# A change to a kernel

A Trainium2 kernel in raw Bass. Each change is traced through the code before it is run; then its result is given, and at the end why.

## The inputs

The reference program's inputs, by name, type and shape:

~~~text
L0_attn_x: float32 [16, 256, 128]
L0_attn_w_attn: float32 [128, 384]
L0_attn_b_attn: float32 [384]
L0_attn_w_proj: float32 [128, 128]
L0_attn_b_proj: float32 [128]
L0_ffn_router_w: float32 [128, 8]
L0_ffn_router_b: float32 [8]
L0_ffn_w1: float32 [8, 128, 1024]
L0_ffn_b1: float32 [8, 1024]
L0_ffn_w2: float32 [8, 512, 128]
L0_ffn_b2: float32 [8, 128]
L1_attn_Wq: float32 [128, 128]
L1_attn_Wk: float32 [128, 128]
L1_attn_Wv: float32 [128, 128]
L1_attn_Wo: float32 [128, 128]
L1_attn_gn_weight: float32 [128]
L1_attn_gn_bias: float32 [128]
L1_ffn_wqkv: float32 [2, 128, 1536]
L1_ffn_q_scale: float32 [2, 64]
L1_ffn_k_scale: float32 [2, 64]
L1_ffn_wo: float32 [2, 512, 128]
L1_ffn_ln_g: float32 [2, 128]
L1_ffn_ln_b: float32 [2, 128]
L1_ffn_w1: float32 [2, 128, 682]
L1_ffn_b1: float32 [2, 682]
L1_ffn_w2: float32 [2, 341, 128]
L1_ffn_b2: float32 [2, 128]
~~~

## The kernel

This version passes the check below. Parts that the changes do not touch are left out, as marked.

~~~python
import numpy as np
from contextlib import ExitStack
import concourse.bass as bass
from concourse import mybir
F32 = mybir.dt.float32
BF16 = mybir.dt.bfloat16
ACT = mybir.ActivationFunctionType
ALU = mybir.AluOpType
AX = mybir.AxisListType
P = 128
B, T = 16, 256
N = B * T
MASKED = -1e30
LH, LD, WIN = 8, 64, 64
# ... lines 15 to 23 left out
def ds(start, size):
    return bass.ds(start, size)
def rounds(eng, first, count, tail, body):
    for i in range(first):
        body(i)
    with eng.Fori(first, count) as i:
        body(i)
    for i in range(count, count + tail):
        body(i)
def clear(nc, sems):
    with nc.Block() as block:
        @block.sync
        def _(sp):
            for x in sems:
                sp.sem_clear(x)
def runs(u, total):
    return not isinstance(u, int) or 0 <= u < total
def at_least(u, n):
    return not isinstance(u, int) or u >= n
def local_attention(nc, g, layer):
# ... lines 44 to 46 left out
    with ExitStack() as ctx:
        def sb(name, shape, dt=F32):
            return ctx.enter_context(nc.sbuf_tensor(f"la{g.n}_{name}", shape, dt))
        sems = []
        def sem(name):
            sems.append(ctx.enter_context(nc.semaphore(f"la_{name}")))
            return sems[-1]
# ... lines 54 to 69 left out
        h_ready, proj_ready, sq_ready, v_ready = sem("h_ready"), sem("proj_ready"), sem("sq_ready"), sem("v_ready")
        turned, summed, ss_ready, ln_ready, rn_ready = sem("turned"), sem("summed"), sem("ss_ready"), sem("ln_ready"), sem("rn_ready")
        qk_ready, s1_ready, mx_done, hi_done, mx_ready = sem("qk_ready"), sem("s1_ready"), sem("mx_done"), sem("hi_done"), sem("mx_ready")
        mT_ready, mrow_ready, s2_ready, p_ready = sem("mT_ready"), sem("mrow_ready"), sem("s2_ready"), sem("p_ready")
        ol_ready, rl_done, o_ready, zo_ready, z_ready = sem("ol_ready"), sem("rl_done"), sem("o_ready"), sem("zo_ready"), sem("z_ready")
        h_zero, h_low, mrow_zero = sem("h_zero"), sem("h_low"), sem("mrow_zero")
        ctx.callback(clear, nc, sems)
        block = ctx.enter_context(nc.Block())
        mm = nc.tensor.matmul
        @block.tensor
        def _(pe):
            def body(i):
                for j in range(CH):
# ... lines 83 to 122 left out
                    if runs(u, U):
                        pe.wait_ge(sq_ready, u + 1)
                        pe.wait_ge(turned, u + 1)
                        mm(qk_ps[:, :], g.head64[:, :], sq[:, :], start=True, stop=True).then_inc(ss_ready, 1)
# ... lines 127 to 140 left out
                    if j == CH - 1 and runs(i - 1, B):
                        pe.wait_ge(o_ready, CH * i)
                        pe.wait_ge(turned, CH * i + j if not isinstance(i, int) else min(CH * i + j, U))
# ... lines 144 to 146 left out
                    if runs(s, U):
# ... lines 148 to 153 left out
                        for k in range(2):
                            mm(qk_ps[:, k * T:(k + 1) * T], wq[:, k, j, :], hT[:, 0, :], start=(k == 0), stop=(k == 1), skip_group_check=True)
                        for t in range(2):
                            mm(v_ps[:, t * P:(t + 1) * P], hT[:, 0, t * P:(t + 1) * P], wq[:, 2, j, :], start=(t == 0), stop=(t == 1), skip_group_check=True)
                        if j == CH - 1 and runs(i - 1, B):
                            pe.wait_ge(z_ready, i)
                        for k in range(2):
                            ins = mm(rot_ps[:, k * T:(k + 1) * T], wq[:, 3 + k, j, :], hT[:, 0, :], start=(k == 0), stop=(k == 1), skip_group_check=True)
# ... lines 162 to 164 left out
            rounds(pe, 2, B, 1, body)
        @block.gpsimd
        def _(pool):
# ... lines 168 to 170 left out
            def body(i):
                for j in range(CH):
                    s = CH * i + j
                    u = s - 1
                    if runs(u, U):
# ... lines 176 to 178 left out
                        pool.tensor_tensor(t3[:, :], t1[:, :], t2[:, :], ALU.add).then_inc(summed, 1)
                    if j == 0 and runs(i, B):
                        if at_least(i, 1):
                            pool.wait_ge(proj_ready, CH * i)
                        z = g.z[:, ds(i * T, T)] if not isinstance(i, int) else g.z[:, i * T:(i + 1) * T]
# ... lines 184 to 190 left out
            rounds(pool, 2, B, 1, body)
        @block.scalar
        def _(act):
            act.preload_act_table_set(LN_EXP)
            act.wait_ge(mrow_zero, 1)
            def body(i):
                for j in range(CH):
                    s = CH * i + j
                    u = s - 1
                    if runs(u, U):
# ... lines 201 to 205 left out
                        act.activation(v[:, c, :, :].rearrange("p a b -> p (a b)"), v_ps[:, 0:T], ACT.Copy).then_inc(v_ready, 1)
                    u = s - 3
                    if runs(u, U):
# ... lines 209 to 211 left out
                        act.activation(mrow[0:4, :], m2[0][0:4, 0:P].bitcast(BF16), ACT.Copy).then_inc(mrow_ready, 1)
                    u = s - 1
                    if runs(u, U):
                        act.wait_ge(ss_ready, u + 1)
                        act.activation(lnn[:, :], qk_ps[:, :], ACT.Ln, scale=float(2 ** 20), bias=g.tiny[:, 0:1]).then_inc(ln_ready, 1)
# ... lines 217 to 219 left out
                        act.activation(rn[:, :], lnn[:, :], ACT.Exp, scale=-0.5, bias=g.tiny[:, 1:2]).then_inc(rn_ready, 1)
# ... lines 221 to 226 left out
            rounds(act, 2, B, 1, body)
        @block.vector
        def _(dve):
            def body(i):
                for j in range(CH):
                    s = CH * i + j
                    u = s - 1
                    if runs(u, U):
# ... lines 235 to 237 left out
                        dve.tensor_tensor(t2[:, :], rot_ps[:, :], tab[:, 1, :], ALU.mult)
                        dve.wait_ge(sq_ready, u + 1)
                        dve.tensor_tensor(t1[:, :], qk_ps[:, :], tab[:, 0, :], ALU.mult).then_inc(turned, 1)
                    u = s - 4
                    if runs(u, U):
# ... lines 243 to 248 left out
                        dve.tensor_tensor(oT[:, c, :], ol[:, 0:T], rl[:, :], ALU.mult).then_inc(o_ready, 1)
                    u = s - 2
                    if runs(u, U):
# ... lines 252 to 257 left out
                        dve.tensor_scalar(mp[:, :, 0, :], mx[:, :, :], -1.0, None, ALU.mult).then_inc(hi_done, 1)
                        dve.wait_ge(hi_done, u + 1)
                        dve.scalar_tensor_tensor(mp[:, :, 1, :], mx[:, :, :], -1.0, mp[:, :, 0, :], ALU.mult, ALU.subtract).then_inc(mx_ready, 1)
                    u = s - 1
                    if runs(u, U):
# ... lines 263 to 267 left out
                        dve.scalar_tensor_tensor(qk[:, c, :], rn[:, :], 1e12, t3[:, :], ALU.min, ALU.mult).then_inc(qk_ready, 1)
                    if j == CH - 1 and runs(i - 1, B):
                        dve.wait_ge(zo_ready, i)
                        b = i - 1
                        z = g.z[:, ds(b * T, T)] if not isinstance(i, int) else g.z[:, b * T:(b + 1) * T]
                        dve.tensor_tensor(z, rot_ps[:, 0:T], z, ALU.add).then_inc(z_ready, 1)
            rounds(dve, 2, B, 1, body)
def constants():
# ... lines 276 to 281 left out
    f["ones"] = np.ones((P, P), np.float32)
    f["tiny"] = np.tile(np.array([1e-18, 10 * np.log(2.0), EPS, 0], np.float32), (P, 1))
    pos = np.arange(T, dtype=np.float32)
    half = np.arange(0, LD, 2, dtype=np.float32)
    inv = (1.0 / np.float32(10000.0) ** (half / np.float32(LD))).astype(np.float32)
    ang = (pos[:, None] * inv[None]).astype(np.float32).astype(np.float64)
    base = ((half + 0.4 * LD) / (1.4 * LD)).astype(np.float64)
# ... lines 289 to 294 left out
    f["l1_base"] = np.stack([np.concatenate([c * x * 8.0, c / x], 1), np.concatenate([s * x * 8.0, s / x], 1)], 1)
# ... lines 296 to 300 left out
    f["l0_tab"] = np.stack([np.concatenate([c * r8, c], 1), np.concatenate([s * r8, s], 1)], 1)
    c, s = np.cos(ang8)[:, d8 % 4].T, np.sin(ang8)[:, d8 % 4].T * np.where(d8 < 4, -1.0, 1.0)[:, None]
    gam = 1.0 - 2.0 ** (-5.0 - (ch // SD)[:, None])
    up, down = gam ** pos[None].astype(np.float64) * r8, gam ** -pos[None].astype(np.float64)
    f["r1_tab"] = np.stack([np.concatenate([c * up, c * down], 1), np.concatenate([s * up, s * down], 1)], 1)
    f["ones_j"] = np.broadcast_to(np.arange(32)[None, None] // SD == np.arange(4)[None, :, None], (P, 4, 32))
    f["head_center"] = eye - (ch[:, None] // SD == ch[None] // SD) / SD
    f["head_mean"] = (ch[:, None] // SD == ch[None] // SD) / SD
# ... lines 309 to 315 stand in the diff
    f["tri_01"] = np.concatenate([seen, full], 1)
    b["tri_k"] = (1 - seen) * MASKED
    b["tri_q"] = (1 - seen.T) * MASKED
    spread = np.zeros((P, 2, 2, 4, P))
    for which, parts in enumerate(((0, 0, 1, 1), (0, 1, 0, 1))):
        for q in range(4):
            for j in range(4):
                for r, part in enumerate(parts):
# ... lines 324 to 327 left out
    f["block_of"] = np.tile(np.arange(BLOCKS), (P, 1))
# ... lines 329 to 341 left out
    f = {k: np.ascontiguousarray(v.reshape(P, -1), np.float32) for k, v in f.items()}
    b = {k: v.reshape(P, -1) for k, v in b.items()}
    return f, b
def layer_norm(nc, g, src, dst, center, mean, shift=False, gain=None, bias=None, load=None):
# ... lines 346 to 349 left out
    with ExitStack() as ctx:
        g.n += 1
        def sb(name, shape, dt=F32):
            return ctx.enter_context(nc.sbuf_tensor(f"ln{g.n}_{name}", shape, dt))
        sems = []
        def sem(name):
            sems.append(ctx.enter_context(nc.semaphore(f"ln_{name}")))
            return sems[-1]
# ... lines 358 to 362 left out
        h_zero, h_low, h_ready, c_ready, sq_ready = sem("h_zero"), sem("h_low"), sem("h_ready"), sem("c_ready"), sem("sq_ready")
        var_ready, ln_ready, r_ready, normed_ready, done = sem("var_ready"), sem("ln_ready"), sem("r_ready"), sem("normed_ready"), sem("done")
        ctx.callback(clear, nc, sems)
        block = ctx.enter_context(nc.Block())
        cb, vb = g.bank[0:NB], g.bank[NB:2 * NB]
        @block.sync
        def _(sp):
            if load is not None:
                sp.dma_start(load[0], load[1]).then_inc(load[2], 16)
                sp.wait_ge(load[2], 16)
# ... lines 373 to 404 left out
        def _(act):
            act.preload_act_table_set(LN_EXP)
            for s in range(U + LAG):
# ... lines 408 to 413 left out
                if u >= 0:
# ... lines 415 to 417 left out
                    act.activation(lnv[:, u % 2, :], vb[u % NB], ACT.Ln, bias=g.tiny[:, 2:3]).then_inc(ln_ready, 1)
# ... lines 419 to 423 left out
        def _(dve):
            for u in range(U):
# ... lines 426 to 429 left out
                dve.tensor_tensor(out, cb[u % NB], rstd[:, u % NB, :], ALU.mult).then_inc(normed_ready, 1)
                if gain is not None:
                    dve.wait_ge(normed_ready, u + 1)
                    dve.tensor_scalar(part(dst, u), normed[:, u % 2, :], gain, bias, ALU.mult, ALU.add).then_inc(done, 1)
def gated_ffn(nc, g, layer, last):
# ... lines 435 to 437 left out
    w1, b1, w2, b2 = g.l1_w1[layer], g.l1_b1[layer], g.l1_w2[layer], g.l1_b2[layer]
    with ExitStack() as ctx:
        g.n += 1
        def sb(name, shape, dt=F32):
            return ctx.enter_context(nc.sbuf_tensor(f"ff{g.n}_{name}", shape, dt))
        sems = []
        def sem(name):
            sems.append(ctx.enter_context(nc.semaphore(f"ff_{name}")))
            return sems[-1]
        gl = sb("gl", [P, NC, W])
        y = sb("y", [P, 2, NC, W])
        up_ready, gl_ready, y_ready, down_ready, z_ready, x_ready = (sem(x) for x in ("up_ready", "gl_ready", "y_ready", "down_ready", "z_ready", "x_ready"))
        ctx.callback(clear, nc, sems)
        block = ctx.enter_context(nc.Block())
        def part(x, s):
            return x[:, ds(s * W, W)] if not isinstance(s, int) else x[:, s * W:(s + 1) * W]
        @block.tensor
        def _(pe):
            def body(i):
                for j in range(2):
                    s = 2 * i + j
                    if runs(s, U):
                        for c, (c0, n) in enumerate(HCH):
                            if at_least(s, 1):
                                pe.wait_ge(y_ready, NC * (s - 1) + c + 1)
                            for half in range(2):
                                ins = nc.tensor.matmul(g.bank[2 * c + half][0:n], w1[:, half * HID + c0:half * HID + c0 + n], part(g.hn, s), start=True, stop=True)
                            ins.then_inc(up_ready, 1)
                    u = s - 1
                    if runs(u, U):
                        pe.wait_ge(y_ready, NC * (u + 1))
                        if at_least(u, 2):
                            pe.wait_ge(z_ready, u - 1)
                        for c, (c0, n) in enumerate(HCH):
                            ins = nc.tensor.matmul(g.bank[6 + (1 - j)], w2[0:n, c, :], y[0:n, 1 - j, c, :], start=(c == 0), stop=(c == NC - 1))
                        ins.then_inc(down_ready, 1)
            rounds(pe, 2, U // 2, 1, body)
        @block.scalar
        def _(act):
            def body(i):
                for j in range(2):
                    s = 2 * i + j
                    if runs(s, U):
                        for c, (c0, n) in enumerate(HCH):
                            act.wait_ge(up_ready, NC * s + c + 1)
                            act.activation(gl[0:n, c, :], g.bank[2 * c + 1][0:n], ACT.Gelu, bias=b1[0:n, NC + c:NC + c + 1]).then_inc(gl_ready, 1)
            rounds(act, 1, U // 2, 0, body)
        @block.vector
        def _(dve):
            def body(i):
                for j in range(2):
                    s = 2 * i + j
                    if runs(s, U):
                        for c, (c0, n) in enumerate(HCH):
                            dve.wait_ge(gl_ready, NC * s + c + 1)
                            if c == 0 and at_least(s, 2):
                                dve.wait_ge(down_ready, s - 1)
                            dve.scalar_tensor_tensor(y[0:n, j, c, :], g.bank[2 * c][0:n], b1[0:n, c:c + 1], gl[0:n, c, :], ALU.add, ALU.mult).then_inc(y_ready, 1)
                    u = s - 1
                    if runs(u, U):
                        dve.wait_ge(down_ready, u + 1)
                        dve.scalar_tensor_tensor(part(g.z, u), g.bank[6 + (1 - j)], b2, part(g.z, u), ALU.add, ALU.add).then_inc(z_ready, 1)
                        if last:
                            dve.wait_ge(z_ready, u + 1)
                            dve.scalar_tensor_tensor(part(g.x, u), part(g.z, u), 0.5, part(g.x, u), ALU.mult, ALU.add).then_inc(x_ready, 1)
            rounds(dve, 2, U // 2, 1, body)
def project_residual(nc, g, w, bias):
    W = 2 * T
    U = N // W
    with ExitStack() as ctx:
        g.n += 1
        sems = [ctx.enter_context(nc.semaphore(f"pj_{x}")) for x in ("out_ready", "x_ready")]
        out_ready, x_ready = sems
# ... lines 511 to 515 left out
        def _(pe):
            def body(i):
                for j in range(2):
# ... lines 519 to 521 left out
                    nc.tensor.matmul(g.bank[j], w, part(g.hn, s), start=True, stop=True).then_inc(out_ready, 1)
            rounds(pe, 1, U // 2, 0, body)
        @block.vector
        def _(dve):
            def body(i):
                for j in range(2):
                    s = 2 * i + j
                    dve.wait_ge(out_ready, s + 1)
                    if bias is None:
                        dve.tensor_tensor(part(g.x, s), g.bank[j], part(g.x, s), ALU.add).then_inc(x_ready, 1)
                    else:
                        dve.scalar_tensor_tensor(part(g.x, s), g.bank[j], bias, part(g.x, s), ALU.add, ALU.add).then_inc(x_ready, 1)
# ... lines 534 to 538 left out
def small_head_attention(nc, g, w, tab, qkv_bias, softmax):
# ... lines 540 to 544 left out
    with ExitStack() as ctx:
        g.n += 1
        def sb(name, shape, dt=F32):
            return ctx.enter_context(nc.sbuf_tensor(f"sa{g.n}_{name}", shape, dt))
        sems = []
        def sem(name):
            sems.append(ctx.enter_context(nc.semaphore(f"sa_{name}")))
            return sems[-1]
# ... lines 553 to 567 left out
        (h_ready, v_zero, proj_ready, v_ready, turned, qk_ready, hi_ready, lo_ready, rows_ps, rows_act, rows_dve,
         s1_ready, mx_done, hi_done, mx_ready, mT_ready, mrow_ready, s2_ready, p_ready, pv_ready, rl_done, o_ready, out_ready) = (sem(x) for x in names)
        ctx.callback(clear, nc, sems)
        block = ctx.enter_context(nc.Block())
        mm = nc.tensor.matmul
# ... lines 573 to 586 left out
        def _(pe):
# ... lines 588 to 616 left out
            def body(i):
                for s, b, k, e in steps(i):
# ... lines 619 to 645 left out
                    if e % 2 and runs(u, U):
# ... lines 647 to 653 left out
                        for part in range(2 if softmax else 1):
                            for q0, col, n, kt in ((0, 0, T, 0), (P, T, P, 1)):
                                for q in range(4):
                                    cs = slice(32 * q, 32 * q + 32)
# ... lines 658 to 692 left out
        def _(pool):
# ... lines 694 to 696 left out
            def body(i):
                for k in range(2):
# ... lines 699 to 706 left out
                    pool.tensor_tensor(qk[:, :], t1[:, :], t2[:, :], ALU.add).then_inc(qk_ready, 1)
                    pool.wait_ge(qk_ready, b + 1)
            rounds(pool, 1, B // 2, 0, body)
        def rows_out(eng, copy, b, k, q, bank, ready):
            half = q // 2
            eng.wait_ge(rows_ps, 4 * b + 2 * half + q % 2 + 1)
            if at_least(b, 2):
                eng.wait_ge(s2_ready, EACH * (b - 1))
            copy(qks[:, k, q, :], bank[:, :]).then_inc(ready, 1)
        @block.scalar
        def _(act):
# ... lines 718 to 729 left out
            def high(b):
# ... lines 731 to 733 left out
                act.activation(hi[:, :], qk[:, :], ACT.Copy).then_inc(hi_ready, 1)
            def copy(dst, src):
                return act.activation(dst, src, ACT.Copy)
            def body(i):
                for s, b, k, e in steps(i):
                    u = s - 1
                    if softmax and runs(u, U):
# ... lines 741 to 744 left out
                        act.activation(mrow[0:4, :], mT, ACT.Copy).then_inc(mrow_ready, 1)
# ... lines 746 to 757 left out
                    if e == 2 and runs(b - 1, B):
                        if softmax:
                            act.wait_ge(o_ready, b)
                            act.activation(tokens(g.hn, b - 1), o[:, :], ACT.Identity, bias=qkv_bias[:, 2:3]).then_inc(out_ready, 1)
                        else:
                            act.wait_ge(pv_ready, 4 * b)
                            act.activation(tokens(g.hn, b - 1), ol[:, 0:T], ACT.Copy).then_inc(o_ready, 1)
# ... lines 765 to 770 left out
        def _(dve):
            def turn(b):
# ... lines 773 to 775 left out
                for n in range(2):
                    cs = slice(n * T, (n + 1) * T)
                    if qkv_bias is None:
                        dve.tensor_tensor(t1[:, cs], qk_ps[:, cs], tab[:, 0, cs], ALU.mult)
                        ins = dve.tensor_tensor(t2[:, cs], rot_ps[:, cs], tab[:, 1, cs], ALU.mult)
                    else:
                        dve.scalar_tensor_tensor(t1[:, cs], qk_ps[:, cs], qkv_bias[:, n:n + 1], tab[:, 0, cs], ALU.add, ALU.mult)
                        ins = dve.scalar_tensor_tensor(t2[:, cs], rot_ps[:, cs], qkv_bias[:, 3 + n:4 + n], tab[:, 1, cs], ALU.add, ALU.mult)
                ins.then_inc(turned, 1)
            def low(b):
# ... lines 786 to 788 left out
                dve.tensor_tensor(lo[:, :], qk[:, :], hi[:, :].bitcast(F32), ALU.subtract).then_inc(lo_ready, 1)
            def copy(dst, src):
                return dve.tensor_copy(dst, src)
            def body(i):
                for s, b, k, e in steps(i):
                    if softmax and runs(s, U):
# ... lines 795 to 800 left out
                        dve.tensor_scalar(mp[:, :, 0, :], mx[:, :, :], -1.0, None, ALU.mult).then_inc(hi_done, 1)
                        dve.wait_ge(hi_done, s + 1)
                        dve.scalar_tensor_tensor(mp[:, :, 1, :], mx[:, :, :], -1.0, mp[:, :, 0, :], ALU.mult, ALU.subtract).then_inc(mx_ready, 1)
                    if not softmax and runs(s, U):
# ... lines 805 to 808 left out
                        dve.tensor_tensor(pr[:, e % 4, :, 0:T], src[:, :, 0:T], g.tri_01[:, 0:T].unsqueeze(1).to_broadcast([P, 2, T]), ALU.mult)
                        dve.tensor_tensor(pr[:, e % 4, :, T:TRI], src[:, :, T + P:2 * T], g.tri_01[:, 0:P].unsqueeze(1).to_broadcast([P, 2, P]), ALU.mult).then_inc(p_ready, 1)
                    if e == 1 and runs(b + 1, B):
                        turn(b + 1)
                    if softmax and e == 2 and runs(b - 1, B):
# ... lines 814 to 816 left out
                        if at_least(b, 2):
                            dve.wait_ge(out_ready, b - 1)
                        dve.tensor_tensor(o[:, :], ol[:, 0:T], rl[:, :], ALU.mult).then_inc(o_ready, 1)
# ... lines 820 to 827 left out
            rounds(dve, 1, B // 2 - 1, 2, body)
EX, FH = 8, 512
TILES = N // P
BLOCKS = TILES + EX
def route(nc, g, turn):
    with ExitStack() as ctx:
        g.n += 1
        def sb(name, shape, dt=F32):
            return ctx.enter_context(nc.sbuf_tensor(f"ro{g.n}_{name}", shape, dt))
        sems = []
        def sem(name):
            sems.append(ctx.enter_context(nc.semaphore(f"ro_{name}")))
            return sems[-1]
        I32 = mybir.dt.int32
        logit = sb("logit", [P, TILES, EX])
        score = sb("score", [P, TILES, EX])
        onehot = sb("onehot", [P, TILES, EX])
        run = [sb(f"run{k}", [P, TILES, EX]) for k in range(2)]
        top = sb("top", [P, TILES])
        top2 = sb("top2", [P, TILES])
        full = sb("full", [P, EX])
        full_i = sb("full_i", [P, EX], I32)
        ends = [sb(f"ends{k}", [P, EX]) for k in range(2)]
        first = sb("first", [P, EX])
        total = sb("total", [P, TILES, EX])
        pos = sb("pos", [P, TILES])
        owner = sb("owner", [P, BLOCKS, EX])
        owned = sb("owned", [P, BLOCKS])
        xt = g.z[:, :].rearrange("p (t c) -> p t c", t=TILES)
        logits_ready, onehot_ready, counts_ready, xt_ps, xt_ready, place_ready, step = (sem(x) for x in (
            "logits_ready", "onehot_ready", "counts_ready", "xt_ps", "xt_ready", "place_ready", "step"))
        ctx.callback(clear, nc, sems)
        block = ctx.enter_context(nc.Block())
        lg_ps = g.bank[0][:, 0:TILES * EX].rearrange("p (t e) -> p t e", e=EX)
        pre_ps = g.bank[1][:, 0:TILES * EX].rearrange("p (t e) -> p t e", e=EX)
        cnt_ps = g.bank[2][:, 0:TILES * EX].rearrange("p (t e) -> p t e", e=EX)
        @block.tensor
        def _(pe):
            for t in range(TILES):
                ins = nc.tensor.matmul(lg_ps[:, t, :], g.hn[:, t * P:(t + 1) * P], g.router_w, start=(t == 0), stop=(t == TILES - 1), skip_group_check=True)
            ins.then_inc(logits_ready, 1)
            def turn_tokens(q):
                if q >= 4:
                    pe.wait_ge(xt_ready, q - 3)
                for k in range(4):
                    t = 4 * q + k
                    ins = nc.tensor.transpose(g.bank[3 + q % 4][:, k * P:(k + 1) * P], g.hn[:, t * P:(t + 1) * P], g.ident32)
# ... lines 875 to 878 left out
            nc.tensor.matmul(g.bank[1][:, 0:TILES * EX], g.before, onehot[:, :, :].rearrange("p t e -> p (t e)"), start=True, stop=True)
            nc.tensor.matmul(g.bank[2][:, 0:TILES * EX], g.ones, onehot[:, :, :].rearrange("p t e -> p (t e)"), start=True, stop=True).then_inc(counts_ready, 1)
# ... lines 881 to 883 left out
        def _(act):
            for q in range(TILES // 4):
                act.wait_ge(xt_ps, q + 1)
                act.activation(xt[:, 4 * q:4 * q + 4, :].rearrange("p t c -> p (t c)"), g.bank[3 + q % 4], ACT.Copy).then_inc(xt_ready, 1)
        @block.vector
        def _(dve):
# ... lines 890 to 894 left out
            each = lambda x, n=TILES: x.unsqueeze(1).to_broadcast([P, n, EX])
            one = lambda x, n=TILES: x.unsqueeze(2).to_broadcast([P, n, EX])
            dve.wait_ge(logits_ready, 1)
            link(dve.tensor_tensor(logit[:, :, :], lg_ps, each(g.router_b), ALU.add))
            link(dve.reduce_max(top[:, :], logit[:, :, :], AX.X))
            link(dve.tensor_tensor(score[:, :, :], logit[:, :, :], one(top[:, :]), ALU.is_equal))
            link(dve.tensor_tensor(score[:, :, :], score[:, :, :], each(g.down8), ALU.mult))
# ... lines 902 to 907 left out
            while k < TILES:
                dve.tensor_copy(run[1 - cur][:, 0:k, :], run[cur][:, 0:k, :])
                link(dve.tensor_tensor(run[1 - cur][:, k:, :], run[cur][:, k:, :], run[cur][:, 0:TILES - k, :], ALU.add))
                cur, k = 1 - cur, 2 * k
            inc = run[cur]
            link(dve.tensor_scalar(full[:, :], inc[:, TILES - 1, :], float(P - 1), None, ALU.add))
# ... lines 914 to 918 left out
            while k < EX:
                dve.tensor_copy(ends[1 - e][:, 0:k], ends[e][:, 0:k])
                link(dve.tensor_tensor(ends[1 - e][:, k:], ends[e][:, k:], ends[e][:, 0:EX - k], ALU.add))
                e, k = 1 - e, 2 * k
            end = ends[e]
            link(dve.tensor_tensor(first[:, :], end[:, :], full[:, :], ALU.subtract))
            link(dve.tensor_scalar(first[:, :], first[:, :], float(P), None, ALU.mult))
            link(dve.tensor_tensor(total[:, :, :], pre_ps, inc[:, :, :], ALU.add))
            link(dve.tensor_tensor(total[:, :, :], total[:, :, :], each(first[:, :]), ALU.add))
            link(dve.tensor_tensor(total[:, :, :], total[:, :, :], cnt_ps, ALU.subtract))
            link(dve.tensor_tensor(total[:, :, :], total[:, :, :], onehot[:, :, :], ALU.mult))
            link(dve.reduce_sum(pos[:, :], total[:, :, :], AX.X))
            dve.tensor_copy(g.place[:, :], pos[:, :])
            link(dve.tensor_tensor(owner[:, :, :], one(g.block_of, BLOCKS), each(end[:, :], BLOCKS), ALU.is_ge))
            link(dve.reduce_sum(owned[:, :], owner[:, :, :], AX.X))
            link(dve.tensor_scalar(owned[:, :], owned[:, :], float(EX - 1), None, ALU.min))
            dve.tensor_copy(g.block_expert[:, :], owned[:, :]).then_inc(place_ready, 1)
        @block.gpsimd
        def _(pool):
            pool.wait_ge(place_ready, 1)
            for t in range(TILES):
                pool.wait_ge(xt_ready, t // 4 + 1)
                pool.indirect_dma_start(out=g.sorted_x, out_offset=bass.IndirectOffsetOnAxis(ap=g.place[:, t:t + 1], axis=0),
                                        in_=xt[:, t, :], in_offset=None).then_inc(g.sent, 16)
# ... lines 943 to 948 stand in the diff
            return ctx.enter_context(nc.sbuf_tensor(f"ex{g.n}_{name}", shape, dt))
        sems = []
        def sem(name):
            sems.append(ctx.enter_context(nc.semaphore(f"ex_{name}")))
            return sems[-1]
        xb = sb("xb", [P, 2, P])
# ... lines 955 to 973 stand in the diff
                for k in range(2):
                    s = 2 * i + k
                    if runs(s, BLOCKS):
# ... lines 977 to 993 stand in the diff
                    if runs(s, BLOCKS):
                        pe.wait_ge(xb_ready[k], 16 * (i + 1))
                        if at_least(s, 1):
                            pe.wait_ge(xT_ready, s)
# ... lines 998 to 1031 stand in the diff
                for k in range(2):
                    s = 2 * i + k
# ... lines 1034 to 1054 stand in the diff
            rounds(act, 2, BLOCKS // 2, 2, body)
        @block.vector
        def _(dve):
# ... lines 1058 to 1076 stand in the diff
        yt = g.z[:, :].rearrange("p (t c) -> p t c", t=TILES)
        turned, x_ready = (ctx.enter_context(nc.semaphore(f"co_{x}")) for x in ("turned", "x_ready"))
        sems = [turned, x_ready]
        ctx.callback(clear, nc, sems)
        block = ctx.enter_context(nc.Block())
        @block.gpsimd
        def _(pool):
# ... lines 1084 to 1087 left out
        def _(pe):
            for q in range(TILES // 4):
                pe.wait_ge(g.fetched[q], 64 * turn)
                if q >= 2:
                    pe.wait_ge(x_ready, q - 1)
                for k in range(4):
                    ins = nc.tensor.transpose(g.bank[q % 2][:, k * P:(k + 1) * P], yt[:, 4 * q + k, :], g.ident32)
                ins.then_inc(turned, 1)
        @block.vector
        def _(dve):
            for q in range(TILES // 4):
# ... lines 1099 to 1107 stand in the diff
    out, at = {}, 0
    for name, n in sizes.items():
        out[name] = t[:, at:at + n]
        at += n
    return out
def sizes(names):
    return {k: WEIGHTS[k] for k in names}
COMMON = tuple(k for k in WEIGHTS if k not in EARLY + LATE)
def program(nc, x_in, common_in, early_in, late_in, const_in, const16_in, x_out, phases=None):
    f, b = constants()
    f, b = ({k: v.shape[1] for k, v in c.items()} for c in (f, b))
    with ExitStack() as ctx:
        def sb(name, shape, dt=F32):
            return ctx.enter_context(nc.sbuf_tensor(name, shape, dt))
        cf, cb, wt = sb("cf", [P, sum(f.values())]), sb("cb", [P, sum(b.values())], BF16), sb("wt", [P, sum(sizes(COMMON).values())])
        n_early, n_late = (sum(sizes(x).values()) for x in (EARLY, LATE))
        big = sb("big", [P, max(n_early, n_late)])
        c32, c16 = split_columns(cf, f), split_columns(cb, b)
        w = {**split_columns(wt, sizes(COMMON)), **split_columns(big, sizes(EARLY)), **split_columns(big, sizes(LATE))}
# ... lines 1127 to 1130 left out
        g.ones = c32["ones"]
# ... lines 1132 to 1134 left out
        g.r1_tab = c32["r1_tab"]
        g.ones_j = c32["ones_j"]
        g.head_center = c32["head_center"]
        g.head_mean = c32["head_mean"]
        g.before = c32["before"]
        g.ident32 = c32["ident32"]
        g.tri_01 = c32["tri_01"]
# ... lines 1142 to 1148 stand in the diff
        g.band_q = c16["band_q"]
        g.band_k = c16["band_k"]
        g.pick2 = c16["pick2"]
        g.router_w = w["router_w"]
        g.router_b = w["router_b"]
        g.l0_w1 = w["l0_w1"]
# ... lines 1155 to 1161 stand in the diff
        g.r1_wo = w["r1_wo"]
        g.r1_gain = w["r1_gain"]
        g.r1_bias = w["r1_bias"]
        g.l1_w = w["l1_w"]
        g.l1_wo = w["l1_wo"]
        g.l1_s = w["l1_s"]
        g.l1_gain = w["l1_gain"]
# ... lines 1169 to 1173 left out
        psum = ctx.enter_context(nc.psum_tensor("psum", [P, 8, 512], F32))
        g.bank = [psum[:, k, :] for k in range(8)]
        g.bank_pair3, g.bank_pair5 = psum[:, 3:5, :], psum[:, 5:7, :]
        g.x, g.z, g.hn = sb("x", [P, N]), sb("z", [P, N]), sb("hn", [P, N])
        g.place, g.block_expert = sb("place", [P, TILES], mybir.dt.uint32), sb("block_expert", [P, BLOCKS], mybir.dt.int32)
# ... lines 1179 to 1185 left out
        g.l1_wo = [g.l1_wo[:, l * CH * P:(l + 1) * CH * P].rearrange("p (c k) -> p c k", c=CH) for l in range(2)]
        g.l1_tab = [tabs[:, l].rearrange("p a q n -> p a (q n)") for l in range(2)]
        g.l1_w1 = [g.l1_w1[:, l * 2 * HID:(l + 1) * 2 * HID] for l in range(2)]
        g.l1_b1 = [g.l1_b1[:, l * 6:(l + 1) * 6] for l in range(2)]
        g.l1_w2 = [g.l1_w2[:, l * 3 * P:(l + 1) * 3 * P].rearrange("p (c k) -> p c k", c=3) for l in range(2)]
        g.l1_b2 = [g.l1_b2[:, l:l + 1] for l in range(2)]
        g.sorted_x = nc.dram_tensor("sorted_x", (BLOCKS * P, P), F32, kind="Internal").ap()
# ... lines 1193 to 1204 stand in the diff
                sp.dma_start(g.x[:, :], x_in).then_inc(loaded, 16)
                sp.dma_start(cf[:, :], const_in).then_inc(loaded, 16)
                sp.dma_start(cb[:, :], const16_in).then_inc(loaded, 16)
                sp.dma_start(wt[:, :], common_in).then_inc(loaded, 16)
                sp.dma_start(big[:, 0:n_early], early_in).then_inc(loaded, 16)
# ... lines 1210 to 1219 stand in the diff
            def _(dve):
                dve.memset(g.z[:, :], 0.0).then_inc(zeroed, 1)
                dve.wait_ge(loaded, 80)
                for l in range(2):
                    for a in range(2):
                        for q in range(2):
                            n = l * 4 + a * 2 + q
                            ins = dve.tensor_scalar(tabs[:, l, a, q, :], base[:, a, q * T:(q + 1) * T], g.l1_s[:, n:n + 1], None, ALU.mult)
# ... lines 1228 to 1241 stand in the diff
        g.late_there, g.late_loaded = False, ctx.enter_context(nc.semaphore("late_loaded"))
        def moe():
            g.moe_turns += 1
            layer_norm(nc, g, g.x, g.hn, g.center, g.mean)
            route(nc, g, g.moe_turns)
            experts(nc, g)
            collect(nc, g, g.moe_turns)
# ... lines 1249 to 1252 left out
        def l1_ffn():
# ... lines 1254 to 1256 left out
            for l in range(2):
                local_attention(nc, g, l)
                layer_norm(nc, g, g.z, g.hn, g.center, g.mean, shift=True, gain=g.l1_gain[:, l:l + 1], bias=g.l1_bias[:, l:l + 1])
                gated_ffn(nc, g, l, l == 1)
        def l1_attn():
            layer_norm(nc, g, g.x, g.hn, g.center, g.mean)
            small_head_attention(nc, g, w5(g.r1_w), r1_tab, None, False)
            layer_norm(nc, g, g.hn, g.hn, g.head_center, g.head_mean, gain=g.r1_gain, bias=g.r1_bias)
# ... lines 1265 to 1269 left out
        stored = ctx.enter_context(nc.semaphore("out_stored"))
        with nc.Block() as block:
            @block.sync
            def _(sp):
                sp.dma_start(x_out, g.x[:, :]).then_inc(stored, 16)
                sp.wait_ge(stored, 16)
def lay_out(x):
    a = {k: np.asarray(v) for k, v in x.items()}
    w = {}
# ... lines 1279 to 1287 stand in the diff
    wa, ba = a["L0_attn_w_attn"], a["L0_attn_b_attn"]
    q, k, v = wa[:, 0:P], wa[:, P:2 * P], wa[:, 2 * P:]
    w["l0_w"] = np.stack([q, k, v, q[:, swap2], k[:, swap2]], 1)
    bq, bk, bv = ba[0:P], ba[P:2 * P], ba[2 * P:]
    w["l0_qkv_b"] = np.stack([bq, bk, bv, bq[swap2], bk[swap2]], 1)
    w["l0_wp"], w["l0_bp"] = a["L0_attn_w_proj"], a["L0_attn_b_proj"][:, None]
    q, k, v = a["L1_attn_Wq"].T, a["L1_attn_Wk"].T, a["L1_attn_Wv"].T
# ... lines 1295 to 1298 left out
    swap = np.arange(inner).reshape(-1, 2, LD // 2)[:, ::-1].reshape(-1)
    wl, ws = [], []
    for l in range(2):
        q, k, v = (a["L1_ffn_wqkv"][l][:, n * inner:(n + 1) * inner] for n in range(3))
        wl.append(np.stack([m.reshape(P, CH, P) for m in (q, k, v, q[:, swap], k[:, swap])], 1).reshape(P, -1))
        for order in (ch % LD, swap[ch] % LD):
            ws += [a["L1_ffn_q_scale"][l][order], a["L1_ffn_k_scale"][l][order]]
    w["l1_w"], w["l1_s"] = np.concatenate(wl, 1), np.stack(ws, 1)
    w["l1_wo"] = a["L1_ffn_wo"].reshape(2, CH, P, P).transpose(2, 0, 1, 3)
    w["l1_gain"], w["l1_bias"] = cols(a["L1_ffn_ln_g"]), cols(a["L1_ffn_ln_b"])
    w["l1_w1"] = a["L1_ffn_w1"].transpose(1, 0, 2)
    b1 = np.zeros((P, 2, 6), np.float32)
    w2 = np.zeros((P, 2, 3, P), np.float32)
    for l in range(2):
        for c, (c0, n) in enumerate(HCH):
            b1[:n, l, c] = a["L1_ffn_b1"][l][c0:c0 + n]
            b1[:n, l, 3 + c] = a["L1_ffn_b1"][l][HID + c0:HID + c0 + n]
            w2[:n, l, c] = a["L1_ffn_w2"][l][c0:c0 + n]
    w["l1_b1"], w["l1_w2"], w["l1_b2"] = b1, w2, cols(a["L1_ffn_b2"])
    out = {"x_t": np.ascontiguousarray(a["L0_attn_x"].reshape(N, P).T)}
    for name, keys in (("common", COMMON), ("early", EARLY), ("late", LATE)):
        out[name] = np.ascontiguousarray(np.concatenate([w[k].reshape(P, -1) for k in keys], 1))
    return out
def kernel(**inputs):
# ... lines 1323 to 1327 left out
    arrays = {**lay_out(inputs), "const": np.concatenate(list(f.values()), 1),
              "const16": np.concatenate(list(b.values()), 1).astype(ml_dtypes.bfloat16)}
# ... lines 1330 to 1333 left out
    return np.ascontiguousarray(np.asarray(got).T).reshape(B, T, P)
~~~

## The check

Each version is built for the chip and then run in the instruction-level simulator with its race detector on. The run must end, and the outputs must be finite and agree with the reference within bounds. A version can fail by a data race, a semaphore race, a deadlock, NaN or inf, wrong values, a read of memory that it has not written, or a refusal by the build. The simulator fills memory that was never written with NaN and refuses most reads of bytes that still belong to an earlier tile.

## Change 1, to the kernel above

~~~diff
--- before.py
+++ after.py
@@ -309,7 +309,6 @@
     f["before"] = (ch[:, None] < ch[None]).astype(np.float32)
     b = {}
     b["ident"] = eye
-    b["ones16"] = np.ones((P, P))
     f["ident32"] = eye
     seen = np.triu(np.ones((P, P)))
     full = np.ones((P, P))
@@ -943,6 +942,7 @@
             pool.wait_ge(g.sent, 16 * TILES * turn)
 def experts(nc, g):
     WC = FH // P
+    SPAN = 2 * FH + 2 * WC
     with ExitStack() as ctx:
         g.n += 1
         def sb(name, shape, dt=F32):
@@ -955,19 +955,20 @@
         xT = sb("xT", [P, 2, P])
         sg = sb("sg", [P, 2, FH])
         y = sb("y", [P, 2, FH])
-        yT = sb("yT", [P, 2, FH])
         out = sb("out", [P, 2, P])
         xb_ready = [sem(f"xb_ready{k}") for k in range(2)]
         stored = [sem(f"stored{k}") for k in range(2)]
-        names = ("xT_ps", "xT_ready", "up_ready", "sg_ready", "y_ready", "yT_ps", "yT_ready", "down_ready", "out_ready")
-        xT_ps, xT_ready, up_ready, sg_ready, y_ready, yT_ps, yT_ready, down_ready, out_ready = (sem(x) for x in names)
+        names = ("xT_ps", "xT_ready", "staged", "g_ready", "a_ready", "sg_ready", "y_ready", "down_ready", "out_ready")
+        xT_ps, xT_ready, staged, g_ready, a_ready, sg_ready, y_ready, down_ready, out_ready = (sem(x) for x in names)
         ctx.callback(clear, nc, sems)
         block = ctx.enter_context(nc.Block())
-        b1_rows = g.z[0:3, 0:EX * FH].bitcast(BF16)
-        rowed = sem("rowed")
+        ws = [g.z[:, k * SPAN:(k + 1) * SPAN] for k in range(2)]
         a_ps, g_ps, down_ps = (g.bank[1], g.bank[3]), (g.bank[2], g.bank[4]), (g.bank[6], g.bank[7])
         def rows(x, s):
             return x[ds(s * P, P), :] if not isinstance(s, int) else x[s * P:(s + 1) * P, :]
+        def expert_of(eng, u):
+            at = slice(u, u + 1) if isinstance(u, int) else ds(u, 1)
+            return eng.value_load(g.block_expert[0:1, at], min_val=0, max_val=EX - 1)
         @block.sync
         def _(sp):
             def body(i):
@@ -977,17 +978,17 @@
                         if at_least(s, 2):
                             sp.wait_ge(xT_ps, s - 1)
                         sp.dma_start(xb[:, k, :], rows(g.sorted_x, s)).then_inc(xb_ready[k], 16)
-            for k in range(3):
-                sp.dma_start(b1_rows[k:k + 1, :], g.b1_parts[:, k, :]).then_inc(rowed, 16)
             rounds(sp, 2, BLOCKS // 2, 0, body)
             for k in range(2):
                 sp.wait_ge(stored[k], 16 * (BLOCKS // 2))
         @block.tensor
         def _(pe):
             mm = nc.tensor.matmul
-            def expert_of(u):
-                at = slice(u, u + 1) if isinstance(u, int) else ds(u, 1)
-                return pe.value_load(g.block_expert[0:1, at], min_val=0, max_val=EX - 1)
+            def up(bank, m, first):
+                for c in range(WC):
+                    ins = mm(bank[:, c * P:(c + 1) * P], ws[m][:, first + c * P:first + (c + 1) * P], xT[:, m, :],
+                             start=(c == 0), stop=(c == WC - 1), skip_group_check=True)
+                return ins
             def body(i):
                 for k in range(2):
                     s = 2 * i + k
@@ -998,34 +999,26 @@
                         nc.tensor.transpose(g.bank[0][:, 0:P], xb[:, k, :], g.ident32).then_inc(xT_ps, 1)
                     u, m = s - 1, 1 - k
                     if runs(u, BLOCKS):
-                        e = expert_of(u)
+                        pe.wait_ge(staged, u + 1)
                         pe.wait_ge(xT_ready, u + 1)
                         if at_least(u, 2):
-                            pe.wait_ge(y_ready, u - 1)
-                        for half, bank in ((1, g_ps[m]), (0, a_ps[m])):
-                            mm(bank, g.ones16[0:3, :], b1_rows[:, ds(e * (2 * FH) + half * FH, FH)], start=True, stop=False, skip_group_check=True)
-                            ins = mm(bank, xT[:, m, :], g.l0_w1[:, ds(e * (2 * FH) + half * FH, FH)], start=False, stop=True, skip_group_check=True)
-                        ins.then_inc(up_ready, 1)
-                    u, m = s - 3, 1 - k
+                            pe.wait_ge(sg_ready, u - 1)
+                        up(g_ps[m], m, FH).then_inc(g_ready, 1)
+                    u, m = s - 2, k
                     if runs(u, BLOCKS):
-                        e = expert_of(u)
-                        pe.wait_ge(yT_ready, u + 1)
+                        e = expert_of(pe, u)
+                        pe.wait_ge(y_ready, u + 1)
                         if at_least(u, 2):
                             pe.wait_ge(out_ready, u - 1)
-                        mm(down_ps[m][:, 0:P], g.ones16[0:3, :], g.b2_rows[:, ds(e * P, P)], start=True, stop=False, skip_group_check=True)
                         for c in range(WC):
-                            ins = mm(down_ps[m][:, 0:P], yT[:, m, c * P:(c + 1) * P], g.l0_w2[:, ds(e * FH + c * P, P)], start=False, stop=(c == WC - 1), skip_group_check=True)
+                            ins = mm(down_ps[m][:, 0:P], y[:, m, c * P:(c + 1) * P], g.l0_w2[:, ds(e * FH + c * P, P)], start=(c == 0), stop=(c == WC - 1))
                         ins.then_inc(down_ready, 1)
-                    u, m = s - 2, k
+                    u, m = s - 1, 1 - k
                     if runs(u, BLOCKS):
-                        pe.wait_ge(y_ready, u + 1)
-                        if at_least(u, 1):
-                            pe.wait_ge(yT_ready, u)
-                        for c in range(WC):
-                            ins = nc.tensor.transpose(g.bank[5][:, c * P:(c + 1) * P], y[:, m, c * P:(c + 1) * P], g.ident32)
-                        ins.then_inc(yT_ps, 1)
-            pe.wait_ge(rowed, 48)
-            rounds(pe, 2, BLOCKS // 2, 2, body)
+                        if at_least(u, 2):
+                            pe.wait_ge(y_ready, u - 1)
+                        up(a_ps[m], m, 0).then_inc(a_ready, 1)
+            rounds(pe, 2, BLOCKS // 2, 1, body)
         @block.scalar
         def _(act):
             def body(i):
@@ -1034,21 +1027,18 @@
                     if runs(s, BLOCKS):
                         act.wait_ge(xT_ps, s + 1)
                         if at_least(s, 2):
-                            act.wait_ge(up_ready, s - 1)
+                            act.wait_ge(a_ready, s - 1)
                         act.activation(xT[:, k, :], g.bank[0][:, 0:P], ACT.Copy).then_inc(xT_ready, 1)
                     u, m = s - 1, 1 - k
                     if runs(u, BLOCKS):
-                        act.wait_ge(up_ready, u + 1)
+                        act.wait_ge(g_ready, u + 1)
                         if at_least(u, 2):
                             act.wait_ge(y_ready, u - 1)
-                        act.activation(sg[:, m, :], g_ps[m], ACT.Sigmoid).then_inc(sg_ready, 1)
-                    u, m = s - 2, k
-                    if runs(u, BLOCKS):
-                        act.wait_ge(yT_ps, u + 1)
-                        if at_least(u, 2):
-                            act.wait_ge(down_ready, u - 1)
-                        act.activation(yT[:, m, :], g.bank[5], ACT.Copy).then_inc(yT_ready, 1)
-                    u, m = s - 4, k
+                        for c in range(WC):
+                            at = 2 * FH + WC + c
+                            ins = act.activation(sg[:, m, c * P:(c + 1) * P], g_ps[m][:, c * P:(c + 1) * P], ACT.Sigmoid, bias=ws[m][:, at:at + 1])
+                        ins.then_inc(sg_ready, 1)
+                    u, m = s - 3, 1 - k
                     if runs(u, BLOCKS):
                         act.wait_ge(out_ready, u + 1)
                         act.dma_start(rows(g.sorted_y, u), out[:, m, :]).then_inc(stored[m], 16)
@@ -1058,19 +1048,29 @@
             def body(i):
                 for k in range(2):
                     s = 2 * i + k
+                    if runs(s, BLOCKS):
+                        e = expert_of(dve, s)
+                        if at_least(s, 2):
+                            dve.wait_ge(y_ready, s - 1)
+                        dve.tensor_copy(ws[k], g.l0_w1[:, ds(e * SPAN, SPAN)]).then_inc(staged, 1)
+                    u, m = s - 2, k
+                    if runs(u, BLOCKS):
+                        e = expert_of(dve, u)
+                        dve.wait_ge(down_ready, u + 1)
+                        if at_least(u, 2):
+                            dve.wait_ge(stored[m], 16 * (i - 2 + 1))
+                        dve.tensor_tensor(out[:, m, :], down_ps[m][:, 0:P], g.l0_b2[:, ds(e * P, P)], ALU.add).then_inc(out_ready, 1)
                     u, m = s - 1, 1 - k
                     if runs(u, BLOCKS):
                         dve.wait_ge(sg_ready, u + 1)
+                        dve.wait_ge(a_ready, u + 1)
                         if at_least(u, 2):
-                            dve.wait_ge(yT_ps, u - 1)
-                        dve.tensor_tensor(y[:, m, :], a_ps[m], sg[:, m, :], ALU.mult).then_inc(y_ready, 1)
-                    u, m = s - 3, 1 - k
-                    if runs(u, BLOCKS):
-                        dve.wait_ge(down_ready, u + 1)
-                        if at_least(u, 2):
-                            dve.wait_ge(stored[m], 16 * (i - 2 + k))
-                        dve.tensor_copy(out[:, m, :], down_ps[m][:, 0:P]).then_inc(out_ready, 1)
-            rounds(dve, 3, BLOCKS // 2, 2, body)
+                            dve.wait_ge(down_ready, u - 1)
+                        for c in range(WC):
+                            cs = slice(c * P, (c + 1) * P)
+                            ins = dve.scalar_tensor_tensor(y[:, m, cs], a_ps[m][:, cs], ws[m][:, 2 * FH + c:2 * FH + c + 1], sg[:, m, cs], ALU.add, ALU.mult)
+                        ins.then_inc(y_ready, 1)
+            rounds(dve, 2, BLOCKS // 2, 1, body)
 def collect(nc, g, turn):
     with ExitStack() as ctx:
         g.n += 1
@@ -1099,9 +1099,9 @@
                 dve.wait_ge(turned, q + 1)
                 x = g.x[:, q * 4 * P:(q + 1) * 4 * P]
                 dve.scalar_tensor_tensor(x, g.bank[q % 2], 0.5, x, ALU.mult, ALU.add).then_inc(x_ready, 1)
-EARLY = ("l0_w1", "l0_w2")
+EARLY = ("l0_w1", "l0_w2", "l0_b2")
 LATE = ("l1_w", "l1_wo", "l1_w1", "l1_w2")
-WEIGHTS = dict(router_w=EX, router_b=EX, l0_w1=EX * 2 * FH, l0_w2=EX * FH, l0_b=EX * (2 * FH + P) // P,
+WEIGHTS = dict(router_w=EX, router_b=EX, l0_w1=EX * (2 * FH + 2 * FH // P), l0_w2=EX * FH, l0_b2=EX * P,
                l0_w=5 * P, l0_qkv_b=5, l0_wp=P, l0_bp=1, r1_w=5 * P, r1_wo=P, r1_gain=1, r1_bias=1,
                l1_w=2 * 5 * CH * P, l1_wo=2 * CH * P, l1_s=2 * 4, l1_gain=2, l1_bias=2, l1_w1=2 * 2 * HID, l1_b1=2 * 6, l1_w2=2 * 3 * P, l1_b2=2)
 def split_columns(t, sizes):
@@ -1142,7 +1142,6 @@
         g.down8 = c32["down8"]
         g.block_of = c32["block_of"]
         g.ident = c16["ident"]
-        g.ones16 = c16["ones16"]
         g.tri_k = c16["tri_k"]
         g.tri_q = c16["tri_q"]
         g.spread16 = c16["spread16"]
@@ -1155,7 +1154,7 @@
         g.l0_w2 = w["l0_w2"]
         g.l0_w = w["l0_w"]
         g.l0_qkv_b = w["l0_qkv_b"]
-        g.l0_b = w["l0_b"]
+        g.l0_b2 = w["l0_b2"]
         g.l0_wp = w["l0_wp"]
         g.l0_bp = w["l0_bp"]
         g.r1_w = w["r1_w"]
@@ -1193,12 +1192,7 @@
         g.sorted_y = nc.dram_tensor("sorted_y", (BLOCKS * P, P), F32, kind="Internal").ap()
         spread = sb("spread", [P, 2 * 2 * 4 * P], F32R)
         g.spread = spread[:, :].rearrange("p (w x q n) -> p w x q n", w=2, x=2, q=4)
-        NB1, NB2 = EX * 2 * FH // P, EX
-        parts = sb("bias_parts", [P, 3, NB1 + NB2], BF16)
-        rest = sb("bias_rest", [P, 2, NB1 + NB2])
-        g.b2_rows = sb("b2_rows", [3, EX * P], BF16)[:, :]
-        g.b1_parts = parts[:, :, 0:NB1]
-        loaded, zeroed, cleared, tabled, parted, rowed = (ctx.enter_context(nc.semaphore(x)) for x in ("loaded", "zeroed", "cleared", "tabled", "parted", "rowed"))
+        loaded, zeroed, cleared, tabled = (ctx.enter_context(nc.semaphore(x)) for x in ("loaded", "zeroed", "cleared", "tabled"))
         with nc.Block() as block:
             @block.sync
             def _(sp):
@@ -1210,10 +1204,6 @@
                 sp.wait_ge(zeroed, 1)
                 sp.dma_start(g.sorted_x.rearrange("(p n) c -> p (n c)", p=P)[:, 0:N], g.z[:, :]).then_inc(cleared, 16)
                 sp.dma_start(g.sorted_x.rearrange("(p n) c -> p (n c)", p=P)[:, N:], g.z[:, 0:BLOCKS * P - N]).then_inc(cleared, 16)
-                sp.wait_ge(parted, 5)
-                for k in range(3):
-                    sp.dma_start(g.b2_rows[k:k + 1, :], parts[:, k, NB1:]).then_inc(rowed, 16)
-                sp.wait_ge(rowed, 48)
                 sp.wait_ge(loaded, 80)
                 sp.wait_ge(cleared, 32)
             @block.vector
@@ -1228,14 +1218,6 @@
                 ins.then_inc(tabled, 1)
                 dve.wait_ge(tabled, 1)
                 dve.tensor_copy(spread[:, :], g.spread16)
-                left = g.l0_b
-                for k in range(3):
-                    dve.tensor_copy(parts[:, k, :], left).then_inc(parted, 1)
-                    if k < 2:
-                        dve.wait_ge(parted, 2 * k + 1)
-                        dve.tensor_tensor(rest[:, k, :], left, parts[:, k, :], ALU.subtract).then_inc(parted, 1)
-                        dve.wait_ge(parted, 2 * k + 2)
-                        left = rest[:, k, :]
         g.sent = ctx.enter_context(nc.semaphore("sent"))
         g.fetched = [ctx.enter_context(nc.semaphore(f"fetched{q}")) for q in range(TILES // 4)]
         g.moe_turns = 0
@@ -1279,9 +1261,10 @@
     rows = lambda v: np.broadcast_to(np.asarray(v).reshape(1, -1), (P, np.asarray(v).size))
     cols = lambda v: np.ascontiguousarray(np.asarray(v).reshape(-1, P).T)
     w["router_w"], w["router_b"] = a["L0_ffn_router_w"], rows(a["L0_ffn_router_b"])
-    w["l0_w1"] = a["L0_ffn_w1"].transpose(1, 0, 2)
+    b1 = a["L0_ffn_b1"].reshape(EX, 2 * FH // P, P).transpose(2, 0, 1)
+    w["l0_w1"] = np.concatenate([a["L0_ffn_w1"].transpose(1, 0, 2), b1], 2)
     w["l0_w2"] = a["L0_ffn_w2"].reshape(EX, FH // P, P, P).transpose(2, 0, 1, 3)
-    w["l0_b"] = np.concatenate([a["L0_ffn_b1"].reshape(P, -1), a["L0_ffn_b2"].reshape(P, -1)], 1)
+    w["l0_b2"] = rows(a["L0_ffn_b2"])
     ch = np.arange(P)
     swap2 = ch ^ 1
     swap4 = ch ^ 4
~~~

### Trace

1. The hunks, in order.
- `constants`: drops `b["ones16"]`.
- `experts`: adds `SPAN = 1032`, drops `yT`, and replaces the semaphores `up_ready, yT_ps, yT_ready` with `staged, g_ready, a_ready`. `ws` is two slices of `g.z`. `expert_of` takes an engine.
- SP: drops the bias row loads.
- PE: order per step is transpose(s), gate(s-1), down(s-2), value half(s-1); tail 1.
- ACT: copy(s), four sigmoids for s-1, store s-3.
- DVE: stage(s), out(s-2), y(s-1); first 2, tail 1.
- `EARLY`/`WEIGHTS`: `l0_w1` widened, `l0_b2` added, `l0_b` gone.
- `program`: drops `g.ones16`, `parts`, `rest`, `b2_rows`, and the SP and DVE bias code.
- `lay_out`: packs b1 behind w1 and broadcasts b2.

2. Layout. Is each column where the code reads it? `l0_w1` is (128, 8, 1024+8), so an expert takes 1032 = `SPAN` columns, and `WEIGHTS` gives 8*(1024 + 2*512//128) = 8256. At e=7, `ds(e * SPAN, SPAN)` ends at 7224+1032 = 8256, in bounds. b1 is `reshape(EX, 8, P).transpose(2, 0, 1)`: column 1024+c on partition p holds b1[e, c*128+p]. Columns 1024..1027 belong to the first half and 1028..1031 to the gate. The reads `2 * FH + c` in y and `2 * FH + WC + c` in the sigmoid match.

3. Algebra. `up` computes ws.T @ xT: hidden on partitions, tokens on columns, so a per-partition bias is right. `y[:, m, c*P:(c+1)*P]` is [hidden, token], the stationary operand needed against `l0_w2[:, e*FH+c*P ...]`, whose partition is the hidden index within chunk c. The product is [token, channel], to which b2 (the same row on all partitions) is added. The transpose of y is rightly gone. `(a + b1) * sg` follows from `ALU.add, ALU.mult`.

4. PSUM flags in `up`. Four matmuls write disjoint 128-column parts of one bank, `start=(c == 0)` only. The Trainium skill's PSUM page says that first_mm clears the bits of the whole bank over the written quadrants, and later matmuls overwrite where the bit is clear. All four write 128 partitions, so c=1..3 overwrite. The down group accumulates four products into the same columns with start on c=0, as intended.

5. Is `ws` safely reused? Stage(s) writes `ws[k]`, last used by block s-2, after `dve.wait_ge(y_ready, s - 1)`. That count needs y(s-2), which waited `sg_ready` s-1 and `a_ready` s-1. So the sigmoid, both matmul sets and y of block s-2 are finished. For s=2 the wait is 1, reached by y(0). The new contents reach PE by `staged >= u + 1`, ACT by `g_ready`, and DVE's own scalar reads by `sg_ready`, which lies behind `staged`. The same-engine read-after-write is therefore ordered by completions.

6. Is `g.z` free? Columns 0..2063 of 4096 are used. Route's last Pool line `pool.wait_ge(g.sent, 16 * TILES * turn)` finishes the scatters out of `xt`, and collect refills `g.z` in a later block. Free.

7. Other buffers.
- `xT[:, k]`: copy(s) waits `a_ready >= s - 1`, meaning value half s-2 is done; gate s-2 was issued earlier on PE, and matmuls complete in order.
- `g_ps[m]` (banks 2, 4): gate(u) waits `sg_ready >= u - 1`, so sigmoid u-2 is done.
- `a_ps[m]` (banks 1, 3): waits `y_ready >= u - 1`.
- `down_ps[m]` (banks 6, 7): waits `out_ready >= u - 1`.
- `sg`: sigmoid(u) waits `y_ready >= u - 1`.
- `y`: y(u) waits `down_ready >= u - 1`.
- Bank 0: transpose(s) waits `xT_ready >= s`.
- `xb`: SP still waits `xT_ps >= s - 1`.
In the groups of four, the last instruction alone increments. ACT and DVE queues are strict FIFO on the skill's PSUM page, and each reader waits for that last one. No bank has two engines at once.

8. `out` and `stored`. out(u) with u = 2i+k-2, m = k: earlier stores on `stored[m]` number u//2 = i-1, and the wait is `16 * (i - 2 + 1)` = 16(i-1). At i=2 (u=2 or 3) it is 16; at i=20, u=38, it is 304 = 16*19. The store of u-2 was issued only after out(u-2), which itself waited for store u-4, so one increment per semaphore is in flight. ACT's store uses m = 1-k for s-3, the right parity. SP's final 16*20 equals the 20 stores each.

9. Can it deadlock?
- Step 0: PE transposes 0, ACT copies, DVE stages 0.
- Step 1: transpose 1, gate 0 (staged 1, xT 1), value half 0; ACT sigmoid 0; DVE stage 1, y(0).
- Step 2: transpose 2, gate 1, down 0 (y_ready 1, met), value 1. ACT copy 2 needs a_ready 1, sigmoid 1. DVE stage 2 needs y_ready 1, out(0) needs down 1, y(1) needs sg 2 and a 2.
- General s: PE's down(s-2) needs y(s-2) from DVE step s-1; DVE's out(s-2) needs that down, and y(s-1) needs PE's value half right after it. DVE step s waits only on its own step s-1, PE step s and ACT up to step s; PE step s waits on DVE step s-1 and ACT step s-1. ACT's store s-3 at step s needs out(s-3) from DVE step s-1.
No cycle forms.

10. Ends. PE and DVE run i=20: s=40 does gate 39, down 38, value 39 and y(39); s=41 does down 39 and out 39. ACT with tail 2 stores block 39 at s=42. Inside the register loop i starts at 2, so the smallest u is 1 for ACT's store, which has no conditional wait; every `at_least(u, 2)` elsewhere has u at least 2. Consistent.

11. Legality. `tensor_copy` of 1032 fp32, `tensor_tensor` with one PSUM input, and `scalar_tensor_tensor` with PSUM plus SBUF plus a [P,1] pointer all start at partition 0, so no quadrant mismatch; VectorE gets one PSUM input each. `value_load` moves to DVE too; `block_expert` was written in route's earlier block.

12. Prologue. `l0_b2` now lies in `big`, beside w1 and w2, whose lifetime it shares; its load is the fifth of `loaded` 80. Where late weights overwrite `big` is in left-out lines, but w1 has the same need. With the bias code gone, `dve.tensor_copy(spread...)` ends the DVE block without an increment. Is it finished before use? Block exit already has to order unawaited work, for instance the last `x_ready` of `gated_ffn`, which no printed line waits on before the next block reads `g.x`.

13. Space. `big` goes from 12288 to 13376 columns, +4352 bytes; against it 288 (`l0_b`), 432, 576, 2048 and 256 go. Net +752 bytes, small, and experts lose 4096 of `yT`. The total cannot be formed. Any left-out use of `ones16` cannot be seen.

14. Weighing. No fault was found. The riskiest new access is DVE's overwrite of `ws[k]` while PE and ACT still use the other slot; `dve.wait_ge(y_ready, s - 1)`, standing on `sg_ready` and `a_ready`, closes it. The forecast is that the version passes.

Verdict before the run: it passes the check (chance of passing: 87 in 100).

### Result

The version passed the check. It also gave the right result on a Trainium2 chip.

## Why change 1 passed

A near version failed with a data race:

~~~text
RaceCondition: Single-core race (core 0)
WRITE(z) without proper synchronization with prior op READ(z) which is DVE instruction #61, but this WRITE is only synchronized with DVE instructions through #59.
Prior Instruction I-1117 : DVE TensorScalarPtr wait:S[ex_a_ready]>=1 out=[dt.float32@ex3_y_set:[[1024, 128], [1, 128]]] in=[dt.float32@psum_set+512:[[4096, 128], [1, 128]], dt.float32@z_set+1024:[[4096, 128], [1, 1]], dt.float32@ex3_sg_set:[[1024, 128], [1, 128]]] op0=AluOpType.add reverse0=False op1=AluOpType.mult reverse1=False apply_transpose=False is_tensor_scalar_addr=False is_scalar_tensor_tensor=True is_tensor_tensor_scan=False negate_second_output=False 
[cut]
~~~

From that version to this one:

~~~diff
--- before.py
+++ after.py
@@ -1052,5 +1052,5 @@
                         e = expert_of(dve, s)
                         if at_least(s, 2):
-                            dve.wait_ge(a_ready, s - 1)
+                            dve.wait_ge(y_ready, s - 1)
                         dve.tensor_copy(ws[k], g.l0_w1[:, ds(e * SPAN, SPAN)]).then_inc(staged, 1)
                     u, m = s - 2, k
~~~

The place most easily broken is the reuse of `ws[k]` in `g.z`. Stage(s) overwrites columns that three engines read for block s-2: PE as weights, ACT as the gate bias, and DVE itself as the `[P, 1]` scalars of y(s-2). `dve.wait_ge(y_ready, s - 1)` covers all three. y(s-2) runs only after `sg_ready` and `a_ready` reach s-1, and its last `scalar_tensor_tensor` increments `y_ready` on completion.

The near version waited on `a_ready` at the same count. That shows only that PE has finished; y(s-2) itself waits for the same value, so its own completion is left open. The message names that reader: I-1117 waits `S[ex_a_ready]>=1`, reads `psum_set+512` (bank 1, `a_ps[0]`) and `z_set+1024`, which is `ws[0]` column 2*FH for c=0. So it is y(0). The overwriting instruction is not printed; it is likely the `tensor_copy` of stage(2), synchronized with DVE "only" through #59 while the read is #61.

The deciding rule comes from the message: program order on DVE does not order a later write after an earlier read. The Trainium skill measures a same-engine read-after-write as unsafe, not this write-after-read, and no chip run of the near version is given.

The trace in hindsight. The forecast was right. Step 5 decided it: `y_ready` at s-1 means "the sigmoid, both matmul sets and y of block s-2 are finished", which includes the DVE scalar reads that the near version left open.

Step 11 is false in "VectorE gets one PSUM input each": the staging `tensor_copy` has none, being SBUF to SBUF; the other two have one each.

The recounts hold: 8256 columns, 16*19 = 304, 40 blocks, net +752 bytes. Step 12 rested on left-out lines and on an inference about block exit, and step 13 on an unseen space total and unseen uses of `ones16`. The pass settles those build and ordering doubts for the simulator; the correct chip run covers the passing version.

To carry over. When a change makes a Vector instruction refill a staging slot, check that its wait counts the completion of that engine's own last readers of the slot, not just the semaphore those readers waited on.
